# A change to a kernel

A Trainium2 kernel in Tile for eight cores. Each change is traced through the code before it is run; then its result is given, and at the end why.

## The inputs

From the reference program:

~~~python
kernel_name = 'mk_adaln_ffn_d2_seqx_r8_968af3'
~~~

The reference program's inputs, by name, type and shape, before any split over the cores:

~~~text
x: bfloat16 [32, 128, 128]
cond_512: bfloat16 [32, 64]
L0_cond_weight: bfloat16 [128, 128]
L0_cond_bias: bfloat16 [128]
L0_cond_affine_w: bfloat16 [128, 64]
L0_cond_affine_b: bfloat16 [128]
L0_ffn_Wg: bfloat16 [128, 8]
L0_ffn_W1: bfloat16 [8, 128, 176]
L0_ffn_W2: bfloat16 [8, 128, 176]
L0_ffn_W3: bfloat16 [8, 176, 128]
L0_ffn_Ws1: bfloat16 [128, 352]
L0_ffn_Ws2: bfloat16 [128, 352]
L0_ffn_Ws3: bfloat16 [352, 128]
L1_cond_down_project: bfloat16 [128, 32]
L1_cond_down_gamma: bfloat16 [64, 32]
L1_cond_down_beta: bfloat16 [64, 32]
L1_cond_up_project: bfloat16 [32, 128]
L1_cond_up_gamma: bfloat16 [64, 128]
L1_cond_up_beta: bfloat16 [64, 128]
L1_ffn_ln1_g: bfloat16 [128]
L1_ffn_ln1_b: bfloat16 [128]
L1_ffn_w_qkv: bfloat16 [128, 384]
L1_ffn_b_qkv: bfloat16 [384]
L1_ffn_w_o: bfloat16 [128, 128]
L1_ffn_b_o: bfloat16 [128]
L1_ffn_ln2_g: bfloat16 [128]
L1_ffn_ln2_b: bfloat16 [128]
L1_ffn_gate_w: bfloat16 [128, 8]
L1_ffn_gate_b: bfloat16 [8]
L1_ffn_W1: bfloat16 [8, 128, 512]
L1_ffn_b1: bfloat16 [8, 512]
L1_ffn_W2: bfloat16 [8, 512, 128]
L1_ffn_b2: bfloat16 [8, 128]
~~~

## The kernel

This version passes the check below.

~~~python
import functools
import numpy as np
import ml_dtypes
from contextlib import ExitStack
from concourse import bass, mybir
from concourse.libnrt import (TRN2_NUM_CORES_PER_NODE, PhysicalAddress, get_dma_mask_from_physical,
                              logical_to_physical_core_id)
F32 = mybir.dt.float32
BF16 = mybir.dt.bfloat16
ALU = mybir.AluOpType
ACT = mybir.ActivationFunctionType
AX = mybir.AxisListType
ALL = ("core_a", "core_b", "hbm")
def input_shard_spec():
    return {"x": (ALL, None, None), "cond_512": (ALL, None)}
def _const_table():
    p = np.arange(128)
    ident = np.eye(128, dtype=np.float32)
    fold = np.eye(128, dtype=np.float32)
    fold[127, :] = -1.0
    ejc = np.stack([np.where(p % 32 == 8 * j, -1.0, 0.0) for j in range(4)], axis=1)
    mask = np.stack([((p % 32) // 8 == j).astype(np.float32) for j in range(4)], axis=1)
    sel = np.zeros((128, 128), np.float32)
    for e in range(8):
        sel[e, 16 * e:16 * e + 16] = 1.0 / 16.0
    last = np.stack([(p != 127).astype(np.float32), (p == 127).astype(np.float32)], axis=1)
    return (ident.astype(ml_dtypes.bfloat16),
            np.concatenate([fold, ejc, mask, last, sel], axis=1).astype(ml_dtypes.bfloat16))
@functools.cache
def _phys(node_id_4):
    return [logical_to_physical_core_id(lg, node_id_4, trn_type="TRN2") for lg in range(TRN2_NUM_CORES_PER_NODE)]
def send_to_first(tc, cc, sem, every, mine):
    for arm in tc.SwitchCoreId([mybir.EngineType.Pool]):
        rank = arm.logical % 8
        phys = _phys(arm.node_id_4)
        first = (arm.logical - rank) % TRN2_NUM_CORES_PER_NODE
        dst = phys[first]
        pa = PhysicalAddress.from_phys(dst)
        cc.remote_dma(every[:, rank, :], mine, remote_sem=sem, pid=pa.pnc, routing_id=pa.rid,
                      dma_engine_mask=get_dma_mask_from_physical(phys[first + rank], dst))
        if rank == 0:
            total = sum(get_dma_mask_from_physical(phys[first + r], dst).bit_count() for r in range(8))
            cc.wait_inc(sem, total, acquire=[every])
def after(tc, inst, prev):
    tc.add_manual_dep(inst.ins, prev.ins.name,
                      mybir.DependencyInfo(mybir.DependencyClass.NoSync, mybir.DependencyReason.DATA),
                      reason="queue order")
def ahead(tc, g, n=150):
    with tc.high_priority(offset=n):
        next(g, None)
def drain(*gens):
    for g in gens:
        for _ in g:
            pass
def weave(a, b, na=1, nb=1):
    live = [a, b]
    while live:
        for g, n in ((a, na), (b, nb)):
            if g in live:
                for _ in range(n):
                    if next(g, StopIteration) is StopIteration:
                        live.remove(g)
                        break
def kernel(tc, ins, outs):
    nc = tc.nc
    V, S, G, T, Y = nc.vector, nc.scalar, nc.gpsimd, nc.tensor, nc.sync
    out = outs[0]
    itab, ctab = [nc.inline_tensor(a, name=n) for a, n in zip(_const_table(), ("itab", "ctab"))]
    with ExitStack() as es:
        P1 = es.enter_context(tc.tile_pool(name="persist", bufs=1))
        W = es.enter_context(tc.tile_pool(name="work", bufs=2))
        H3 = es.enter_context(tc.tile_pool(name="hid", bufs=6))
        PM = es.enter_context(tc.tile_pool(name="psm", bufs=6, space=bass.MemoryType.PSUM))
        PC = es.enter_context(tc.tile_pool(name="psacc", bufs=1, space=bass.MemoryType.PSUM))
        def pt(name, shape, dt=BF16):
            return P1.tile(shape, dt, name=name)
        def wt(name, shape, dt=BF16):
            return W.tile(shape, dt, name=name, tag=name)
        def psm(shape, dt=F32):
            return PM.tile(list(shape), dt, name="m", tag="m")
        def row(name):
            return ins[name].rearrange("(o c) -> o c", o=1)
        def col(name):
            return ins[name].rearrange("(c o) -> c o", o=1)
        accs = [PC.tile([128, 256], F32, name=f"acc{h}") for h in range(2)]
        identt = pt("identt", [128, 128])
        consts = pt("consts", [128, 266])
        cond = pt("cond", [4, 64])
        aw = pt("aw", [128, 64])
        wc = pt("wc", [128, 128])
        xtok = pt("xtok", [128, 4, 128])
        cA = pt("cA", [128, 2])
        cB = pt("cB", [128, 8])
        wg = pt("wg", [128, 8])
        ws1 = pt("ws1", [128, 384])
        ws2 = pt("ws2", [128, 384])
        ws3 = pt("ws3", [128, 3, 128])
        w1a = pt("w1a", [128, 8, 176])
        w2a = pt("w2a", [128, 8, 176])
        w3 = pt("w3", [128, 11, 128])
        dp = pt("dp", [128, 32])
        up = pt("up", [32, 128])
        everyA = pt("everyA", [128, 8, 256])
        everyB = [pt(f"everyB{s}", [128, 8, 128]) for s in range(2)]
        gb = pt("gb", [128, 320])
        wqkv = pt("wqkv", [128, 384])
        wo = pt("wo", [128, 128])
        bo_row = pt("bo_row", [1, 128])
        condT = pt("condT", [128, 4])
        wu = pt("wu", [128, 4, 128])
        bor = pt("bor", [128, 128])
        ones1 = pt("ones1", [128, 128])
        acts = [pt(f"act{h}", [128, 256]) for h in range(2)]
        gw = pt("gw", [128, 8])
        grow = pt("grow", [128, 8])
        m1 = pt("m1", [128, 8, 512])
        m2 = pt("m2", [128, 32, 128])
        b2 = pt("b2", [8, 128])
        Y.dma_start(out=cond[:], in_=ins["cond_512"][:, :])
        S.dma_start(out=aw[:], in_=ins["L0_cond_affine_w"][:, :])
        Y.dma_start(out=identt[:], in_=itab[:, :])
        S.dma_start(out=wc[:], in_=ins["L0_cond_weight"][:, :])
        G.dma_start(out=cA[:, 0:1], in_=col("L0_cond_affine_b"))
        G.dma_start(out=cA[:, 1:2], in_=col("L0_cond_bias"))
        xv = ins["x"].rearrange("s l c -> l s c")
        for h in range(2):
            Y.dma_start(out=xtok[:, 2 * h:2 * h + 2, :], in_=xv[:, 2 * h:2 * h + 2, :])
        Y.dma_start(out=ws1[:, 0:352], in_=ins["L0_ffn_Ws1"][:, :])
        Y.dma_start(out=ws2[:, 0:352], in_=ins["L0_ffn_Ws2"][:, :])
        for h in range(2):
            for w, n in ((w1a, "L0_ffn_W1"), (w2a, "L0_ffn_W2")):
                Y.dma_start(out=w[:, 4 * h:4 * h + 4, :], in_=ins[n][4 * h:4 * h + 4].rearrange("e c h -> c e h"))
        G.dma_start(out=wg[:], in_=ins["L0_ffn_Wg"][:, :])
        G.dma_start(out=gb[0:64, 0:32], in_=ins["L1_cond_down_gamma"][:, :])
        G.dma_start(out=gb[0:64, 32:64], in_=ins["L1_cond_down_beta"][:, :])
        G.dma_start(out=gb[0:64, 64:192], in_=ins["L1_cond_up_gamma"][:, :])
        for i, n in enumerate(["L1_ffn_ln1_g", "L1_ffn_ln1_b", "L1_ffn_ln2_g", "L1_ffn_ln2_b"]):
            Y.dma_start(out=cB[:, i:i + 1], in_=col(n))
        Y.dma_start(out=ws3[:, 0:2, :], in_=ins["L0_ffn_Ws3"][0:256, :].rearrange("(c p) k -> p c k", p=128))
        Y.dma_start(out=ws3[0:96, 2, :], in_=ins["L0_ffn_Ws3"][256:352, :])
        Y.dma_start(out=w3[:], in_=ins["L0_ffn_W3"].rearrange("e h k -> (e h) k").rearrange("(p c) k -> p c k", c=11))
        Y.dma_start(out=consts[:], in_=ctab[:, :])
        Y.dma_start(out=cB[:, 4:7], in_=ins["L1_ffn_b_qkv"].rearrange("(k c) -> c k", k=3))
        Y.dma_start(out=wqkv[:], in_=ins["L1_ffn_w_qkv"][:, :])
        Y.dma_start(out=wo[:], in_=ins["L1_ffn_w_o"][:, :])
        ident = identt[:]
        fold = consts[:, 0:128]
        ejc = consts[:, 128:132]
        sel8 = consts[0:8, 138:266]
        zeros = pt("zeros", [128, 128])
        V.memset(zeros[:], 0.0)
        warm = pt("warm", [128, 2], F32)
        S.activation(warm[:], zeros[:, 0:2], ACT.Silu)
        nhalf = pt("nhalf", [128, 4], F32)
        V.memset(nhalf[:], -0.5)
        V.memset(condT[64:128, :], 0.0)
        V.memset(ones1[:], 0.0)
        for r in (0, 32, 64):
            V.memset(ones1[r:r + 1, :], 1.0)
        V.memset(ws1[:, 352:384], 0.0)
        V.memset(ws2[:, 352:384], 0.0)
        V.memset(ws3[96:128, 2, :], 0.0)
        V.memset(gb[64:128, :], 0.0)
        V.memset(grow[:], 0.0)
        for t in (everyA, *everyB):
            V.memset(t[:], 0.0)
        with tc.high_priority(offset=-3000):
            for _ in range(36):
                T.matmul(accs[0][:, 0:128], zeros[:], zeros[:], start=True, stop=True)
        tr_ps = psm([128, 2, 128], BF16)
        T.transpose(tr_ps[0:64, 1, 0:4], cond[:], ident[0:4, 0:4])
        T.transpose(tr_ps[0:64, 0, :], aw[:], ident)
        wc_ps = psm([128, 128], BF16)
        T.transpose(wc_ps[:], wc[:], ident)
        awT = pt("awT", [64, 128])
        wT = pt("wT", [128, 128])
        wT2 = pt("wT2", [128, 128])
        V.tensor_copy(condT[0:64, :], tr_ps[0:64, 1, 0:4])
        V.tensor_copy(awT[:], tr_ps[0:64, 0, :])
        S.activation(wT2[:], wc_ps[:], ACT.Square)
        cAf = pt("cAf", [128, 2], F32)
        V.tensor_copy(cAf[:], cA[:])
        st_ps = psm([128, 8])
        T.matmul(st_ps[:, 0:4], awT[:], condT[0:64, :], start=True, stop=True)
        sT = pt("sT", [128, 4], F32)
        V.tensor_scalar(sT[:], st_ps[:, 0:4], 0.125, cAf[:, 0:1], ALU.mult, ALU.add)
        s2 = pt("s2", [128, 4])
        V.tensor_tensor(s2[:], sT[:], sT[:], ALU.mult)
        V.tensor_copy(wT[:], wc_ps[:])
        d_ps = psm([128, 8])
        T.matmul(d_ps[:, 0:4], wT2[:], s2[:], start=True, stop=True)
        dd = pt("dd", [128, 4], F32)
        V.tensor_scalar(dd[:], d_ps[:, 0:4], 1e-8, None, ALU.add)
        dco = pt("dco", [128, 4], F32)
        for h in range(2):
            dpow = G.tensor_tensor(dco[:, 2 * h:2 * h + 2], dd[:, 2 * h:2 * h + 2], nhalf[:, 0:2], ALU.pow)
        G.dma_start(out=gb[0:64, 192:320], in_=ins["L1_cond_up_beta"][:, :])
        G.dma_start(out=dp[:], in_=ins["L1_cond_down_project"][:, :])
        G.dma_start(out=up[:], in_=ins["L1_cond_up_project"][:, :])
        Y.dma_start(out=m1[:], in_=ins["L1_ffn_W1"].rearrange("e c h -> c e h"))
        Y.dma_start(out=b2[:], in_=ins["L1_ffn_b2"][:, :])
        Y.dma_start(out=bo_row[:], in_=row("L1_ffn_b_o"))
        Y.dma_start(out=gw[:], in_=ins["L1_ffn_gate_w"][:, :])
        Y.dma_start(out=grow[0:1, :], in_=row("L1_ffn_gate_b"))
        for h in range(2):
            Y.dma_start(out=m2[:, 16 * h:16 * h + 16, :],
                        in_=ins["L1_ffn_W2"][4 * h:4 * h + 4].rearrange("e f k -> (e f) k").rearrange("(c p) k -> p c k", p=128))
        weff = pt("weff", [128, 4, 128])
        for b in range(4):
            V.tensor_scalar(weff[:, b, :], wT[:], sT[:, b:b + 1], None, ALU.mult)
        xT = pt("xT", [128, 512])
        yf = pt("yf", [128, 512], F32)
        yT = pt("yT", [128, 512])
        for h in range(2):
            hs = slice(h * 256, h * 256 + 256)
            x_ps = psm([128, 256], BF16)
            for t in range(2):
                T.transpose(x_ps[:, t * 128:(t + 1) * 128], xtok[:, 2 * h + t, :], ident)
            S.copy(xT[:, hs], x_ps[:])
        for h in range(2):
            hs = slice(h * 256, h * 256 + 256)
            y_ps = psm([128, 256])
            for t in range(2):
                b = 2 * h + t
                sl = slice(b * 128, (b + 1) * 128)
                T.matmul(y_ps[:, t * 128:(t + 1) * 128], weff[:, b, :], xT[:, sl], start=True, stop=True)
            for t in range(2):
                b = 2 * h + t
                sl = slice(b * 128, (b + 1) * 128)
                if t == 0:
                    V.tensor_scalar(yf[:, sl], y_ps[:, 0:128], dco[:, b:b + 1], cAf[:, 1:2], ALU.mult, ALU.add)
                else:
                    yact = S.activation(yf[:, sl], y_ps[:, 128:256], ACT.Identity, bias=cAf[:, 1:2],
                                        scale=dco[:, b:b + 1])
            ylast = V.tensor_scalar(yT[:, hs], yf[:, hs], 256.0, -256.0, ALU.min, ALU.max)
        w1p = pt("w1p", [128, 11, 128])
        w2p = pt("w2p", [128, 11, 128])
        def permute(h):
            for eng, dst, src, prev in ((S.copy, w1p, w1a, yact), (V.tensor_copy, w2p, w2a, ylast)):
                inst = eng(dst[:, :, 64 * h:64 * h + 64],
                           src[:].rearrange("q e h -> q (e h)").rearrange("q (p c) -> q c p", c=11)[:, :, 64 * h:64 * h + 64])
                if h == 1 or dst is w2p:
                    after(tc, inst, prev)
        wd = pt("wd", [128, 4, 32])
        zb = pt("zb", [128, 128])
        m1p = pt("m1p", [128, 8, 512])
        cBf = pt("cBf", [128, 8], F32)
        maskf = pt("maskf", [128, 6], F32)
        foldg = pt("foldg", [128, 128])
        g1c, b1c, g2c, b2c, bqc, bkc, bvc = [cBf[:, i:i + 1] for i in range(7)]
        for t in (wu, *acts, bor):
            after(tc, G.memset(t[:], 0.0), dpow)
        vaugs, mexps, nts = [], [], []
        for h in range(2):
            va = pt(f"vaug{h}", [128, 2, 16, 9])
            after(tc, G.memset(va[:, :, :, 8:9], 1.0), dpow)
            me = pt(f"mexp{h}", [128, 2, 128])
            after(tc, G.memset(me[:], 0.0), dpow)
            n2 = pt(f"n2{h}", [128, 2, 128])
            vaugs.append(va)
            mexps.append(me)
            nts.append(n2)
        gwg = pt("gwg", [128, 8])
        def cond1():
            dn_ps = psm([128, 4, 64])
            for b in range(4):
                T.matmul(dn_ps[:, b, :], condT[:, b:b + 1].broadcast_to([128, 128]), gb[:, 0:64], start=True, stop=True)
            up_ps = [psm([32, 2, 256]) for _ in range(2)]
            for b in range(4):
                T.matmul(up_ps[b // 2][:, b % 2, :], condT[:, b:b + 1].broadcast_to([128, 32]), gb[:, 64:320],
                         start=True, stop=True)
            yield
            after(tc, G.tensor_copy(cBf[:, 0:7], cB[:, 0:7]), dpow)
            after(tc, G.tensor_copy(maskf[:], consts[:, 132:138]), dpow)
            dn = pt("dn", [128, 4, 64], F32)
            after(tc, S.copy(dn[:], dn_ps[:]), yact)
            us = pt("us", [32, 4, 256], F32)
            for q in range(2):
                after(tc, S.copy(us[:, 2 * q:2 * q + 2, :], up_ps[q][:]), yact)
            yield
            wdt = pt("wdt", [128, 4, 32], F32)
            after(tc, G.tensor_tensor(wdt[:], dn[:, :, 0:32], dp[:].unsqueeze(1).broadcast_to([128, 4, 32]), ALU.mult), pool_gate[0])
            G.tensor_tensor(wd[:], wdt[:], dn[:, :, 32:64], ALU.add)
            wut = pt("wut", [32, 4, 128], F32)
            for q in range(2):
                bs = slice(2 * q, 2 * q + 2)
                after(tc, G.tensor_tensor(wut[:, bs, :], us[:, bs, 0:128], up[:].unsqueeze(1).broadcast_to([32, 2, 128]), ALU.mult), pool_gate[0])
                G.tensor_tensor(wu[0:32, bs, :], wut[:, bs, :], us[:, bs, 128:256], ALU.add)
            yield
        def fold1():
            after(tc, G.tensor_scalar(foldg[:], fold, g2c, None, ALU.mult), dpow)
            G.tensor_copy(foldg[:, 127:128], cB[:, 3:4])
            for e2 in range(4):
                f_ps = [psm([128, 512]) for _ in range(2)]
                for i in range(2):
                    T.matmul(f_ps[i][:], foldg[:], m1[:, 2 * e2 + i, :], start=True, stop=True)
                for i in range(2):
                    S.copy(m1p[:, 2 * e2 + i, :], f_ps[i][:])
                yield
            G.dma_start(out=m1p[127:128, :, :].rearrange("o e f -> o (e f)"),
                        in_=ins["L1_ffn_b1"].rearrange("e f -> (e f)").rearrange("(o f) -> o f", o=1), accum_op=ALU.add)
            z_ps = psm([128, 128])
            T.matmul(z_ps[:], sel8, b2[:], start=True, stop=True)
            S.copy(zb[:], z_ps[:])
            yield
        def gates(src, wmat, brow, box):
            lg_ps = psm([128, 2, 8])
            for t in range(2):
                T.matmul(lg_ps[:, t, :], src[:, t * 128:(t + 1) * 128], wmat, start=True, stop=brow is None)
                if brow is not None:
                    T.matmul(lg_ps[:, t, :], ones1[:], brow, start=False, stop=True)
            lg = lg_ps
            mx = wt("mx", [128, 2, 8], F32)
            for t in range(2):
                V.max(mx[:, t, :], lg[:, t, :])
            df = wt("df", [128, 2], F32)
            V.tensor_tensor(df[:], mx[:, :, 0], mx[:, :, 1], ALU.subtract)
            th = wt("th", [128, 2], F32)
            S.activation(th[:], df[:], ACT.Tanh, scale=0.5)
            yield
            ga = wt("ga", [128, 2, 8], F32)
            gc = wt("gc", [128, 2, 8], F32)
            V.tensor_tensor(ga[:], lg[:], mx[:, :, 1:2].broadcast_to([128, 2, 8]), ALU.is_ge)
            V.tensor_tensor(gc[:], lg[:], mx[:, :, 0:1].broadcast_to([128, 2, 8]), ALU.is_ge)
            wl = wt("wl", [128, 2], F32)
            V.tensor_scalar(wl[:], th[:], -0.5, 0.5, ALU.mult, ALU.add)
            V.tensor_tensor(gc[:], gc[:], th[:].unsqueeze(2).broadcast_to([128, 2, 8]), ALU.mult)
            V.tensor_tensor(ga[:], ga[:], wl[:].unsqueeze(2).broadcast_to([128, 2, 8]), ALU.mult)
            ge = wt("ge", [128, 2, 128])
            gev = ge[:].rearrange("p t (e r) -> p t e r", r=16)
            g8 = None
            if brow is None:
                V.tensor_tensor(gev, ga[:].unsqueeze(3).broadcast_to([128, 2, 8, 16]),
                                gc[:].unsqueeze(3).broadcast_to([128, 2, 8, 16]), ALU.add)
            else:
                g8 = wt("g8", [128, 2, 8])
                V.tensor_tensor(g8[:], ga[:], gc[:], ALU.add)
                G.tensor_copy(gev, g8[:].unsqueeze(3).broadcast_to([128, 2, 8, 16]))
            yield
            g_ps = psm([128, 256], BF16)
            for t in range(2):
                T.transpose(g_ps[:, t * 128:(t + 1) * 128], ge[:, t, :], ident)
            gt = wt("G", [128, 256])
            S.copy(gt[:], g_ps[:])
            box.append((gt, g8))
            yield
        last_silu = [None]
        PAIRS = [(11, 12), (13, 0), (1, 2), (3, 4), (5, 6), (7, 8), (9, 10)]
        class Ffn0:
            def __init__(self, h, gbox):
                self.h, self.gbox, self.hd = h, gbox, {}
                self.ts = slice(h * 256, (h + 1) * 256)
            def wts(self, c):
                if c < 11:
                    return w1p[:, c, :], w2p[:, c, :], w3[:, c, :]
                q = c - 11
                return ws1[:, 128 * q:128 * q + 128], ws2[:, 128 * q:128 * q + 128], ws3[:, q, :]
            def up(self, k):
                y = yT[:, self.ts]
                pa = psm([128, 2, 256])
                pb = psm([128, 2, 256])
                for i, c in enumerate(PAIRS[k]):
                    T.matmul(pa[:, i, :], self.wts(c)[0], y, start=True, stop=True)
                for i, c in enumerate(PAIRS[k]):
                    T.matmul(pb[:, i, :], self.wts(c)[1], y, start=True, stop=True)
                sa = H3.tile([128, 2, 256], BF16, name="sa", tag="sa")
                hd = self.hd[k] = H3.tile([128, 2, 256], BF16, name="hd", tag="hd")
                last_silu[0] = S.activation(sa[:], pa[:], ACT.Silu)
                V.tensor_tensor(hd[:], sa[:], pb[:], ALU.mult)
            def gate(self, k, eng):
                i0 = 0 if PAIRS[k][0] < 11 else 1
                hd = self.hd[k]
                return eng.tensor_tensor(hd[:, i0:2, :], hd[:, i0:2, :],
                                  self.gbox[0][0][:].unsqueeze(1).broadcast_to([128, 2 - i0, 256]), ALU.mult)
            def down(self, k):
                acc = accs[self.h][:]
                for i, c in enumerate(PAIRS[k]):
                    if c == 11:
                        T.matmul(acc, ident, xT[:, self.ts], start=True, stop=False, skip_group_check=True)
                    T.matmul(acc, self.wts(c)[2], self.hd[k][:, i, :], start=False, stop=(c == 10), skip_group_check=True)
            def out(self):
                x1 = wt("x1", [128, 256])
                S.copy(x1[:], accs[self.h][:])
                return x1
        def stats(src, nm):
            st = wt(nm + "st", [128, 2, 6], F32)
            mv = wt(nm + "mv", [128, 2, 2], F32)
            for t in range(2):
                V.bn_stats(st[:, t, :], src[:, t, :])
            for t in range(2):
                V.bn_aggr(mv[:, t, :], st[:, t, :])
            ve = wt(nm + "ve", [128, 2], F32)
            V.tensor_scalar(ve[:], mv[:, :, 1], 1e-5, None, ALU.add)
            rs = wt(nm + "rs", [128, 2], F32)
            G.tensor_tensor(rs[:], ve[:], nhalf[:, 0:2], ALU.pow)
            return mv, rs
        SC = float(1.0 / np.sqrt(8.0))
        class Attn:
            def __init__(self, h, x1):
                self.h, self.x1 = h, x1
                self.va, self.me = vaugs[h], mexps[h]
                self.x3 = accs[h][:].rearrange("p (t c) -> p t c", t=2)
                self.PT, self.mt = {}, {}
            def pre(self):
                h, x1, va = self.h, self.x1, self.va
                dn = psm([32, 256])
                for t in range(2):
                    T.matmul(dn[:, t * 128:(t + 1) * 128], wd[:, 2 * h + t, :], x1[:, t * 128:(t + 1) * 128], start=True, stop=True)
                yield
                act = self.act = acts[h]
                S.activation(act[0:32, :], dn[:], ACT.Relu)
                x2p = psm([128, 2, 128])
                for t in range(2):
                    T.matmul(x2p[:, t, :], x1[:, t * 128:(t + 1) * 128], ident, start=(t == 0), stop=False, skip_group_check=True)
                for t in range(2):
                    T.matmul(x2p[:, t, :], act[:, t * 128:(t + 1) * 128], wu[:, 2 * h + t, :], start=False, stop=True,
                             skip_group_check=True)
                yield
                mv, rs = stats(x2p, "l1")
                yield
                x2 = x2p
                n = wt("n1", [128, 2, 128])
                for t in range(2):
                    V.tensor_scalar(n[:, t, :], x2[:, t, :], mv[:, t, 0:1], rs[:, t:t + 1], ALU.subtract, ALU.mult)
                yield
                n_ps = psm([128, 256], BF16)
                for t in range(2):
                    T.transpose(n_ps[:, t * 128:(t + 1) * 128], n[:, t, :], ident)
                hT = wt("hT", [128, 256])
                S.activation(hT[:], n_ps[:], ACT.Identity, bias=b1c, scale=g1c)
                yield
                qp = psm([128, 256])
                T.matmul(qp[:], wqkv[:, 0:128], hT[:], start=True, stop=True)
                kp = psm([128, 256])
                T.matmul(kp[:], wqkv[:, 128:256], hT[:], start=True, stop=True)
                vp = psm([128, 2, 128])
                for t in range(2):
                    T.matmul(vp[:, t, :], hT[:, t * 128:(t + 1) * 128], wqkv[:, 256:384], start=True, stop=True)
                qb = wt("qb", [128, 2, 128])
                S.activation(qb[:].rearrange("p s q -> p (s q)"), qp[:], ACT.Identity, bias=bqc)
                kb = self.kb = wt("kb", [128, 2, 128])
                S.activation(kb[:].rearrange("p s q -> p (s q)"), kp[:], ACT.Identity, bias=bkc)
                S.copy(va[:, :, :, 0:8], vp[:].rearrange("p s (h d) -> p s h d", d=8))
                qm = self.qm = wt("qm", [128, 2, 4, 128])
                for j in range(4):
                    V.tensor_scalar(qm[:, :, j, :], qb[:], maskf[:, j:j + 1], None, ALU.mult)
                yield
            def score(self, s, gp):
                gg = (2 * gp, 2 * gp + 1)
                sb = {g: psm([128, 4, 128]) for g in gg}
                for j in range(4):
                    for g in gg:
                        r = slice(32 * g, 32 * g + 32)
                        T.matmul(sb[g][:, j, :], self.qm[r, s, j, :], self.kb[r, s, :], start=True, stop=True)
                for g in gg:
                    V.reduce_max(self.me[:, s, :].rearrange("p (h d) -> p h d", d=8)[:, 4 * g:4 * g + 4, 0],
                                 sb[g][:], axis=AX.X)
            def maxT(self, s):
                mt_ps = psm([128, 128], BF16)
                T.transpose(mt_ps[:], self.me[:, s, :], ident)
                self.mt[s] = wt("mt", [128, 128])
                S.copy(self.mt[s][:], mt_ps[:])
                self.PT[s] = wt("PT", [128, 4, 4, 128])
            def expT(self, s, gg=(0, 1, 2, 3)):
                kb, qm, mt = self.kb, self.qm, self.mt[s]
                rr = {g: slice(32 * g, 32 * g + 32) for g in gg}
                sp = {g: psm([128, 4, 128]) for g in gg}
                for g in gg:
                    T.matmul(sp[g][:].rearrange("p j q -> p (j q)"), kb[rr[g], s, :],
                             qm[rr[g], s, :, :].rearrange("p j q -> p (j q)"), start=True, stop=False,
                             skip_group_check=True)
                for j in range(4):
                    for g in gg:
                        T.matmul(sp[g][:, j, :], ejc[rr[g], j:j + 1].broadcast_to([32, 128]), mt[rr[g], :],
                                 start=False, stop=(j == 3), skip_group_check=True)
                for g in gg:
                    e = S.activation(self.PT[s][:, g, :, :], sp[g][:], ACT.Exp, scale=SC)
                    if self.h == 0 and s == 0:
                        after(tc, e, last_silu[0])
            def value(self, s):
                PT, va = self.PT[s], self.va
                op = psm([128, 16, 9])
                for hh in range(16):
                    T.matmul(op[:, hh, :], PT[:, hh // 4, hh % 4, :], va[:, s, hh, :], start=True, stop=True)
                rc = wt("rc", [128, 16], F32)
                V.reciprocal(rc[:], op[:, :, 8])
                ob = wt("ob", [128, 16, 8])
                V.tensor_tensor(ob[:], op[:, :, 0:8], rc[:].unsqueeze(2).broadcast_to([128, 16, 8]), ALU.mult)
                yield
                ot_ps = psm([128, 128], BF16)
                T.transpose(ot_ps[:], ob[:].rearrange("p h d -> p (h d)"), ident)
                oT = wt("oT", [128, 128])
                S.copy(oT[:], ot_ps[:])
                T.matmul(self.x3[:, s, :], oT[:], wo[:], start=False, stop=(s == 1), skip_group_check=True)
                yield
            def bias(self):
                bo_ps = psm([1, 128])
                T.matmul(bo_ps[:], cB[:, 6:7], wo[:], start=True, stop=True)
                V.tensor_tensor(bor[0:1, :], bo_ps[:], bo_row[:], ALU.add)
                G.tensor_scalar(gwg[:], gw[:], g2c, None, ALU.mult)
                bg_ps = psm([128, 8])
                T.matmul(bg_ps[:], cB[:, 3:4].broadcast_to([128, 128]), gw[:], start=True, stop=True)
                hi = pt("hi", [128, 8])
                V.tensor_copy(grow[32:33, :], bg_ps[32:33, :])
                V.tensor_copy(hi[64:65, :], bg_ps[64:65, :])
                V.tensor_tensor(grow[64:65, :], bg_ps[64:65, :], hi[64:65, :], ALU.subtract)
            def resid(self):
                h, x1, x3 = self.h, self.x1, self.x3
                for t in range(2):
                    sl = slice(t * 128, (t + 1) * 128)
                    T.matmul(x3[:, t, :], x1[:, sl], ident, start=(t == 0), stop=False, skip_group_check=True)
                    T.matmul(x3[:, t, :], self.act[:, sl], wu[:, 2 * h + t, :], start=False, stop=False, skip_group_check=True)
                    T.matmul(x3[:, t, :], ones1[:], bor[:], start=False, stop=False, skip_group_check=True)
            def post(self):
                x3 = self.x3
                mv, rs = stats(x3, "l2")
                yield
                n2 = nts[self.h]
                for t in range(2):
                    V.tensor_scalar(n2[:, t, :], x3[:, t, :], mv[:, t, 0:1], rs[:, t:t + 1], ALU.subtract, ALU.mult)
                yield
                n_ps = psm([128, 256], BF16)
                for t in range(2):
                    T.transpose(n_ps[:, t * 128:(t + 1) * 128], n2[:, t, :], ident)
                nF = wt("nF", [128, 256])
                S.copy(nF[:], n_ps[:])
                self.nT = wt("nT", [128, 256])
                S.activation(self.nT[:], n_ps[:], ACT.Identity, bias=maskf[:, 5:6], scale=maskf[:, 4:5])
                gbox = []
                yield from gates(nF, gwg[:], grow[:], gbox)
                self.g1, g8 = gbox[0]
                self.xe = wt("xe", [128, 8, 256])
                for e2 in range(4):
                    gps = psm([128, 2, 256])
                    for i in range(2):
                        for t in range(2):
                            T.matmul(gps[:, i, t * 128:(t + 1) * 128],
                                     g8[:, t, 2 * e2 + i:2 * e2 + i + 1].broadcast_to([128, 128]), ident,
                                     start=True, stop=True)
                    V.tensor_tensor(self.xe[:, 2 * e2:2 * e2 + 2, :], self.nT[:].unsqueeze(1).broadcast_to([128, 2, 256]),
                                    gps[:], ALU.mult)
                    if e2 % 2:
                        yield
        def moe(h, at, mines):
            x1, g1, acc = at.x1, at.g1, at.x3
            for t in range(2):
                T.matmul(acc[:, t, :], x1[:, t * 128:(t + 1) * 128], ident, start=False, stop=False, skip_group_check=True)
            late = []
            def down(c0, hd):
                for t in range(2):
                    for i in range(2):
                        T.matmul(acc[:, t, :], hd[:, i, t * 128:(t + 1) * 128], m2[:, c0 + i, :], start=False,
                                 stop=(c0 + i == 31), skip_group_check=True)
            for e in range(8):
                xe = at.xe[:, e, :]
                for q in range(2):
                    k = 2 * e + q
                    u = psm([128, 2, 256])
                    for i in range(2):
                        c = 2 * q + i
                        T.matmul(u[:, i, :], m1p[:, e, 128 * c:128 * c + 128], xe, start=True, stop=True)
                    hd = H3.tile([128, 2, 256], BF16, name="mh", tag="mh")
                    if k % 8 in (2, 5, 7):
                        V.tensor_scalar(hd[:], u[:], 0.0, None, ALU.max)
                    else:
                        S.activation(hd[:], u[:], ACT.Relu)
                    if len(late) >= 2:
                        down(*late.pop(0))
                    late.append((4 * e + 2 * q, hd))
                yield
            for t in range(2):
                T.matmul(acc[:, t, :], g1[:, t * 128:(t + 1) * 128], zb[:], start=False, stop=False, skip_group_check=True)
            for one in late:
                down(*one)
            for t in range(2):
                if t == 0:
                    S.copy(mines[:, t, :], acc[:, t, :])
                else:
                    V.tensor_copy(mines[:, t, :], acc[:, t, :])
            yield
        def hot(g):
            ahead(tc, g)
        mineA = pt("mineA", [128, 2, 128])
        mineB = pt("mineB", [128, 2, 128])
        ov = out.rearrange("(r q s) l c -> q s l r c", r=8, q=2)
        with tc.collective(replica_groups=[list(range(8))], shared_outs=[e[:] for e in (everyA, *everyB)], sems=3) as cc:
            g0a, g0b, pool_gate = [], [], []
            fa, fb = Ffn0(0, g0a), Ffn0(1, g0b)
            ga, gb_ = gates(yT[:, 0:256], wg[:], None, g0a), gates(yT[:, 256:512], wg[:], None, g0b)
            permute(0)
            c1 = cond1()
            next(c1)
            fa.up(0)
            permute(1)
            next(ga)
            fa.up(1)
            next(c1)
            fa.up(2)
            hot(ga)
            fa.up(3)
            next(ga)
            fa.down(0)
            fa.gate(1, V)
            fa.gate(2, G)
            fa.up(4)
            pool_gate.append(fa.gate(3, G))
            fa.down(1)
            next(gb_)
            fa.up(5)
            fa.gate(4, V)
            next(gb_)
            fa.up(6)
            fa.gate(5, V)
            fb.up(0)
            fa.down(2)
            fa.down(4)
            fa.gate(6, V)
            next(gb_)
            fb.up(1)
            fa.down(5)
            fa.down(3)
            drain(c1)
            fb.up(2)
            fa.down(6)
            A = Attn(0, fa.out())
            ap = A.pre()
            fb.gate(1, V)
            fb.down(0)
            fb.up(3)
            hot(ap)
            fb.gate(2, G)
            fb.down(1)
            fb.up(4)
            hot(ap)
            fb.gate(3, G)
            hot(ap)
            fb.down(2)
            fb.up(5)
            fb.gate(4, V)
            hot(ap)
            f1 = fold1()
            next(f1)
            fb.up(6)
            after(tc, S.activation(warm[:], zeros[:, 0:2], ACT.Exp), last_silu[0])
            next(f1)
            fb.down(3)
            fb.gate(5, V)
            hot(ap)
            fb.down(4)
            fb.gate(6, V)
            hot(ap)
            fb.down(5)
            fb.down(6)
            with tc.high_priority(offset=60):
                B = Attn(1, fb.out())
            bp = B.pre()
            A.score(0, 0)
            A.score(0, 1)
            next(f1)
            next(f1)
            A.bias()
            hot(bp)
            hot(bp)
            A.score(1, 0)
            next(bp)
            A.maxT(0)
            A.expT(0, (0, 1))
            next(bp)
            next(bp)
            A.expT(0, (2, 3))
            A.resid()
            A.score(1, 1)
            next(bp)
            A.maxT(1)
            v = A.value(0)
            next(v)
            A.expT(1)
            drain(v)
            B.score(0, 0)
            B.score(0, 1)
            v = A.value(1)
            next(v)
            drain(v)
            B.score(1, 0)
            B.maxT(0)
            ap = A.post()
            next(ap)
            B.expT(0)
            B.score(1, 1)
            next(ap)
            next(ap)
            B.resid()
            B.maxT(1)
            next(ap)
            v = B.value(0)
            next(v)
            B.expT(1)
            drain(v)
            next(ap)
            drain(ap)
            drain(f1)
            ma = moe(0, A, mineA)
            v = B.value(1)
            next(ma)
            next(v)
            next(ma)
            drain(v)
            weave(B.post(), ma)
            send_to_first(tc, cc, cc.sems[0], everyA[:], mineA[:].rearrange("p s c -> p (s c)"))
            ev = everyA[:].rearrange("p r (s c) -> p r s c", s=2)
            for s in range(2):
                Y.dma_start(out=ov[0, s], in_=ev[:, :, s, :])
            drain(moe(1, B, mineB))
            for s in range(2):
                send_to_first(tc, cc, cc.sems[1 + s], everyB[s][:], mineB[:, s, :])
            for s in range(2):
                (Y if s == 0 else S).dma_start(out=ov[1, s], in_=everyB[s][:])
~~~

## The check

Each version is built for the chip and then run in the instruction-level simulator with its race detector on. The run must end, and the outputs must be finite and agree with the reference within bounds. A version can fail by a data race, a semaphore race, a deadlock, NaN or inf, wrong values, a read of memory that it has not written, or a refusal by the build. The simulator fills memory that was never written with NaN and refuses most reads of bytes that still belong to an earlier tile. Tile gives a tile its slot at its first write; tiles of one tag take their slots in the order in which the code first writes them, while other ready work may be reordered; a deadlock over slots is found when the kernel is built.

## Change 1, to the kernel above

~~~diff
--- before.py
+++ after.py
@@ -422,8 +422,8 @@
                 n = wt("n1", [128, 2, 128])
                 for t in range(2):
                     V.tensor_scalar(n[:, t, :], x2[:, t, :], mv[:, t, 0:1], rs[:, t:t + 1], ALU.subtract, ALU.mult)
-                yield
                 n_ps = psm([128, 256], BF16)
+                yield
                 for t in range(2):
                     T.transpose(n_ps[:, t * 128:(t + 1) * 128], n[:, t, :], ident)
                 hT = wt("hT", [128, 256])
@@ -453,8 +453,9 @@
                         r = slice(32 * g, 32 * g + 32)
                         T.matmul(sb[g][:, j, :], self.qm[r, s, j, :], self.kb[r, s, :], start=True, stop=True)
                 for g in gg:
-                    V.reduce_max(self.me[:, s, :].rearrange("p (h d) -> p h d", d=8)[:, 4 * g:4 * g + 4, 0],
-                                 sb[g][:], axis=AX.X)
+                    i = V.reduce_max(self.me[:, s, :].rearrange("p (h d) -> p h d", d=8)[:, 4 * g:4 * g + 4, 0],
+                                     sb[g][:], axis=AX.X)
+                return i
             def maxT(self, s):
                 mt_ps = psm([128, 128], BF16)
                 T.transpose(mt_ps[:], self.me[:, s, :], ident)
@@ -511,21 +512,24 @@
                     T.matmul(x3[:, t, :], x1[:, sl], ident, start=(t == 0), stop=False, skip_group_check=True)
                     T.matmul(x3[:, t, :], self.act[:, sl], wu[:, 2 * h + t, :], start=False, stop=False, skip_group_check=True)
                     T.matmul(x3[:, t, :], ones1[:], bor[:], start=False, stop=False, skip_group_check=True)
-            def post(self):
+            def post(self, behind=None):
                 x3 = self.x3
                 mv, rs = stats(x3, "l2")
                 yield
                 n2 = nts[self.h]
                 for t in range(2):
-                    V.tensor_scalar(n2[:, t, :], x3[:, t, :], mv[:, t, 0:1], rs[:, t:t + 1], ALU.subtract, ALU.mult)
-                yield
+                    i = V.tensor_scalar(n2[:, t, :], x3[:, t, :], mv[:, t, 0:1], rs[:, t:t + 1], ALU.subtract, ALU.mult)
+                    if behind is not None:
+                        after(tc, i, behind[0])
                 n_ps = psm([128, 256], BF16)
+                yield
                 for t in range(2):
                     T.transpose(n_ps[:, t * 128:(t + 1) * 128], n2[:, t, :], ident)
                 nF = wt("nF", [128, 256])
                 S.copy(nF[:], n_ps[:])
                 self.nT = wt("nT", [128, 256])
                 S.activation(self.nT[:], n_ps[:], ACT.Identity, bias=maskf[:, 5:6], scale=maskf[:, 4:5])
+                yield
                 gbox = []
                 yield from gates(nF, gwg[:], grow[:], gbox)
                 self.g1, g8 = gbox[0]
@@ -666,10 +670,10 @@
             A.maxT(0)
             A.expT(0, (0, 1))
             next(bp)
-            next(bp)
             A.expT(0, (2, 3))
+            A.score(1, 1)
             A.resid()
-            A.score(1, 1)
+            next(bp)
             next(bp)
             A.maxT(1)
             v = A.value(0)
@@ -680,32 +684,48 @@
             B.score(0, 1)
             v = A.value(1)
             next(v)
+            B.score(1, 0)
             drain(v)
-            B.score(1, 0)
             B.maxT(0)
-            ap = A.post()
+            behind = []
+            ap = A.post(behind)
             next(ap)
             B.expT(0)
-            B.score(1, 1)
-            next(ap)
+            behind.append(B.score(1, 1))
             next(ap)
             B.resid()
             B.maxT(1)
             next(ap)
+            next(ap)
             v = B.value(0)
             next(v)
             B.expT(1)
+            next(ap)
             drain(v)
             next(ap)
-            drain(ap)
+            v = B.value(1)
+            hot(v)
+            next(ap)
             drain(f1)
             ma = moe(0, A, mineA)
-            v = B.value(1)
             next(ma)
-            next(v)
+            hot(v)
             next(ma)
-            drain(v)
-            weave(B.post(), ma)
+            bp = B.post()
+            next(bp)
+            next(ma)
+            next(ma)
+            next(bp)
+            next(ma)
+            next(bp)
+            next(ma)
+            next(bp)
+            next(ma)
+            next(bp)
+            next(bp)
+            next(ma)
+            drain(bp)
+            drain(ma)
             send_to_first(tc, cc, cc.sems[0], everyA[:], mineA[:].rearrange("p s c -> p (s c)"))
             ev = everyA[:].rearrange("p r (s c) -> p r s c", s=2)
             for s in range(2):
~~~

### Trace

1. The diff, hunk by hunk.
 - `Attn.pre`: `n_ps = psm(...)` moves above a `yield` (PSUM tag "m", 6 slots).
 - `score`: keeps the last `V.reduce_max` as `i` and returns it.
 - `post`: takes `behind`, loses the yield after the `n2` loop but gains one after `n_ps = psm(...)`, adds `after(tc, i, behind[0])`, and gains a yield after `self.nT`.
 - Driver, first part: one `next(bp)` moves past `A.resid()`; `A.score(1, 1)` moves ahead of `A.resid()`.
 - Driver, second part: `B.score(1, 0)` moves ahead of `drain(v)`; the `next(ap)` calls are redistributed; `drain(ap)` goes; `B.value(1)` starts earlier and runs under `hot`; `weave(B.post(), ma)` becomes explicit `next` calls and two drains.

2. Does the early `psm` call take a PSUM slot before it is needed? A tile gets its slot at its first write, and the first write of `n_ps` is still `T.transpose(n_ps[...], n[:, t, :], ident)` after the yield. The number of yields in `pre` stays at six: after `dn`, after `x2p`, after `stats`, after `n_ps`, after `hT`, after `qm`. No slot moves because of the call alone.

3. Is `B.pre` complete before `B.score(0, 0)`? The advances of `bp` are `hot`, `hot`, `next` after `A.score(1, 0)`, `next` after `A.expT(0, (0, 1))`, then two `next(bp)` after `A.resid()`. That makes six, so the sixth yield, after the `qm` loop, is reached. `B.qm`, `B.kb` and `va` all have writers ahead of `B.score`. Closed by the count.

4. Does moving `A.score(1, 1)` ahead of `A.resid()` upset the accumulator? `score` writes its own "m" tiles and `me`; `resid` writes `x3`, which is `accs[0]`. They share no tile. `A.resid()` still comes before `A.value(0)`, whose `T.matmul(self.x3[:, s, :], oT[:], wo[:], start=False, ...)` needs the start from `resid`. Each accumulator tile is padded to a bank of its own, so no other group's `first_mm` touches its written bits; the Trainium skill's PSUM page gives the whole 2 KiB bank as the zero region. Order kept.

5. Slots of tag "m" around `B.pre`: number `x2p` as 0. `A.score(1, 0)` gives 1 and 2, `A.maxT(0)` 3, `A.expT(0, (0, 1))` 4 and 5. The last read of `x2p` is the `n` loop in the fourth advance, emitted ahead of tile 6, which is the first tile of `A.expT(0, (2, 3))`. That loop depends on `stats` only, not on tile 6 or later. `A.score(1, 1)` then takes 8 and 9, and `n_ps` 10. No cycle.

6. Is `behind[0]` present when read? `behind.append(B.score(1, 1))` stands before the second `next(ap)`, which runs the `n2` loop. `score` returns the last VectorE `reduce_max`; the `n2` instructions are VectorE too. Could the NoSync edge make a cycle? `B.score(1, 1)` depends on `B.qm`, `B.kb` and "m" slots. Its slots are freed by `B.expT(0)` and earlier readers, none of which waits for `n2` of A. `B.post()` passes none, so `behind is not None` is false there. Closed.

7. How far does `A.post` run? The yields of the new `post`, in order:
 - y1 after `stats(x3, "l2")`,
 - y2 after `n_ps = psm(...)`,
 - y3 after `self.nT`,
 - y4 in `gates` after `th`,
 - y5 after `ge`,
 - y6 after `box.append`,
 - y7 at `e2` = 1,
 - y8 at `e2` = 3, by `if e2 % 2: yield`.
 The earlier version had seven yields, five `next(ap)` and a `drain(ap)` for the rest.

8. The advances of `ap` in the new driver:
 - 1 right after `ap = A.post(behind)`,
 - 2 after `behind.append(...)`,
 - 3 and 4 after `B.maxT(1)`,
 - 5 after `B.expT(1)`,
 - 6 after `drain(v)`,
 - 7 after `hot(v)`.
 Then `drain(f1)` and `ma = moe(0, A, mineA)` follow. Is there an eighth? The rest of the hunk advances `ma`, `v` and `bp`, ends with `drain(bp)` and `drain(ma)`, and the unchanged tail has the sends, the stores to `ov` and `moe(1, B, mineB)`. The name `ap` does not appear again. `drain(ap)` is a removed line.

9. What is left unrun? Advance 7 resumes from y6, sets `self.g1` and `self.xe = wt("xe", [128, 8, 256])`, runs `e2` = 0 (experts 0 and 1) and `e2` = 1 (experts 2 and 3), and stops at y7. The bodies of `e2` = 2 and 3 would write `self.xe[:, 4:6, :]` and `self.xe[:, 6:8, :]`. They are never traced, so no instruction writes `A.xe[:, 4:8, :]`.

10. Who reads those bytes? `moe(0, A, mineA)` loops `for e in range(8)` with `xe = at.xe[:, e, :]` and `T.matmul(u[:, i, :], m1p[:, e, 128 * c:128 * c + 128], xe, ...)`. First trip e = 0 reads expert 0, written at `e2` = 0. Trip e = 3 reads expert 3, written at `e2` = 1. Trip e = 4 reads `xe[:, 4, :]`, with no writer. The last, e = 7, likewise. Tag "xe" has two slots and A's is the first tile of the tag, so the slot carries no earlier contents under that tag, and B's tile takes the other slot. The tile has its slot already from the first write at `e2` = 0, so the read meets never-written SBUF. If it ran on, NaN would go through `u`, the hidden tile and `acc` into `mineA` and the output.

11. `B.value(1)`: `v` gets two `hot` calls and has two yields, the second at the end, so its body completes without `drain(v)`; it follows `B.expT(1)`, which writes `B.PT[1]`. `B.value(0)` is drained before `v` is rebound. `B.score(1, 0)` ahead of `drain(v)` of `A.value(1)` holds two "m" tiles whose readers write only `me`. No fault.

12. `B.post` gets six `next(bp)` and a drain, so `B.xe` is complete. `ma` has nine yields: two advances before `bp`, six among its steps, then a drain. `next(bp)` first appears after `hot(v)` has finished `x3` of B. These counts close.

13. Weighing: steps 2 to 6, 11 and 12 close. Steps 7 to 10 leave one fault, certain on every schedule: eight yields, seven advances, no drain, so experts 4 to 7 of A's `xe` are read unwritten. The read precedes any NaN in an output, though the same fault could be reported as NaN. The forecast is a read of memory that was never written.

Verdict before the run: it reads memory that it has not written, or goes out of bounds (chance of passing: 3 in 100).

### Result

The version read memory that it had not written, or went out of bounds.

~~~text
concourse.bass_interp.WorkerFailure: Worker process crashed during simulation: 1 (exit code 1), 2 (exit code 1), 3 (exit code 1), 4 (exit code 1), 5 (exit code 1), 6 (exit code 1), 7 (exit code 1), 8 (exit code 1)
Worker 1 raised RuntimeError: Attempt to read data for sbuf tensor xe_1101 (id: 176) accessed memory that's uninitialized
(The other workers' errors are in this exception's `raised`, and on stderr.)
~~~

## Trying a fix

Step 9 found this fault. The unread half of `xe_1101` is A's `xe` for experts 4 to 7, left unwritten by seven advances of an eight-yield `post`. A repair can exhaust `ap` before `moe(0, A, mineA)`; the seventh advance stands just there.

~~~diff
--- before.py
+++ after.py
@@ -706,5 +706,5 @@
             v = B.value(1)
             hot(v)
-            next(ap)
+            drain(ap)
             drain(f1)
             ma = moe(0, A, mineA)
~~~

`drain(ap)` runs from y6 to the end, so all four `e2` bodies write `xe` before `moe` reads it. It adds two "m" tiles, each read by one VectorE multiply whose inputs already exist. The open `op` tile of `B.value(1)` has its readers traced before them, so no slot cycle shows. The main risk is a fault in the later interleaving of `B.post` with `ma`, which the first run did not get through; its counts close. Chance of passing: 90 in 100.

The patched version passed the check.

The run confirms that exhausting `ap` ahead of `moe(0, A, mineA)` cures the fault; it was not run on a chip. In the cause, "unread half" should be "unwritten half": `moe` does read it. The patch gives up only the change's stop at y7: the last two `e2` bodies are traced with the seventh advance, as `drain(ap)` had them before the change. No run tested the change's other hunks alone.

## Why change 1 failed

The rule comes from the code: work left in a Python generator emits no instructions, and Tile can order only accesses that exist. Before the change `drain(ap)` protected these lines, since it ran whatever was left of `post` however its yields were counted.

A chip would be harmed too (not run): the code gives it no instruction that writes those experts, so `m1p` would be multiplied with whatever the slot held.

The trace in hindsight. The forecast of the trace was right. Steps 7 to 9 decided it, with step 10 adding the readers. The recount agrees, including six advances for `B.pre`'s six yields, and for `moe` nine yields met by two and six advances plus a drain. The sentence in step 10 that NaN "would go through `u`, the hidden tile and `acc`" is a guess, since no printed line says what the `max` and Relu stages do with NaN; it was not run. The result settles the doubt in step 13, an unwritten read or a NaN, for the former. The patched version's pass supports the closings of steps 2 to 6, 11 and 12 in the simulator alone.

To carry over. When a change moves or adds yields in a generator that emits instructions and replaces its drain with single `next` calls, count yields against advances. Then check that every slice a later loop reads is written by a body that was actually reached.
